# A change to a kernel

A Trainium2 kernel in raw Bass. Each change is traced through the code before it is run; then its result is given, and at the end why.

## The inputs

From the reference program:

~~~python
kernel_name = 'mk_flamingo_gated_d1_seqx_r8_f0e491'
~~~

The reference program's inputs, by name, type and shape:

~~~text
x: float32 [4, 256, 256]
ctx_512: float32 [4, 256, 64]
g_xattn: float32 [1]
g_ffn: float32 [1]
L0_xattn_q_norm_w: float32 [256]
L0_xattn_k_norm_w: float32 [64]
L0_xattn_w_out: float32 [256, 256]
L0_ffn_wq: float32 [256, 2048]
L0_ffn_bq: float32 [2048]
L0_ffn_wk: float32 [256, 2048]
L0_ffn_bk: float32 [2048]
L0_ffn_wv: float32 [256, 2048]
L0_ffn_bv: float32 [2048]
L0_ffn_wo: float32 [2048, 256]
L0_ffn_bo: float32 [256]
L0_ffn_ln1_w: float32 [256]
L0_ffn_ln1_b: float32 [256]
L0_ffn_ln2_w: float32 [256]
L0_ffn_ln2_b: float32 [256]
L0_ffn_w_gate: float32 [256, 4]
L0_ffn_we1: float32 [4, 256, 256]
L0_ffn_be1: float32 [4, 256]
L0_ffn_we2: float32 [4, 256, 256]
L0_ffn_be2: float32 [4, 256]
~~~

## The kernel

This version passes the check below. Parts that the changes do not touch are left out, as marked.

~~~python
from contextlib import ExitStack
import numpy as np
import concourse.bass as bass
from concourse import mybir
F32 = mybir.dt.float32
F32R = mybir.dt.float32r
BF16 = mybir.dt.bfloat16
I32 = mybir.dt.int32
ALU = mybir.AluOpType
ACT = mybir.ActivationFunctionType
AX = mybir.AxisListType
P = 128
B, S, D = 4, 256, 256
NT = B * S // P
KT = D // P
XH, XG, XD = 16, 4, 16
XS = 8
XP = 12
VP, VZ = 128, 96
H, HD = 16, 128
NP = H // 2
U = 2 * B
NU = NP * U
LEAD = 6
E, I, IT = 4, 256, 2
NE = E * IT
WE_CUT = (KT * E * I + NE * D) // NP
BIG = 1e30
EPS = 1e-5
RSQRT_SEED = 1597463007.0
C_ID, C_MASK, C_XCOS, C_XSIN, C_RCOSQ, C_RSINQ, C_RCOSK, C_RSINK, C_TIE = 0, 128, 384, 416, 448, 704, 960, 1216, 1472
C_END = 1488
B_BQ, B_BK, B_L1W, B_L1B, B_L2W, B_L2B, B_BE1, B_END = 0, 16, 32, 34, 36, 38, 40, 48
R_QW, R_KW, R_BO, R_GX, R_GF, R_END = 0, 256, 320, 576, 577, 578
W_Q, W_K, W_V = 0, 1, 2
def build_kernel(nc, x, ctx_in, cst, cols, rows, bv, wqkv, wo, w_out_t, w_gate, be2, we, out):
    with ExitStack() as stack:
        def sb(name, shape, dt=F32):
            return stack.enter_context(nc.sbuf_tensor(name, shape, dt))
        def ps(name, shape=(P, 512), dt=F32):
            return stack.enter_context(nc.psum_tensor(name, list(shape), dt))
        def sem(name):
            return stack.enter_context(nc.semaphore(name))
# ... lines 44 to 55 left out
        hL = sb("hL", [P, KT, NT * P], F32R)
# ... lines 57 to 73 left out
        QT = room[:, 0:4 * NT * P].rearrange("p (c n) -> p c n", c=4)
        V = sb("V", [P, NT, 256])
        sm = sb("sm", [P, 2, 384])
        nm = sb("nm", [P, 2, 2])
        rs = sb("rs", [P, 2, 2])
        PR = sb("PR", [P, 2, 512])
        PTs = sb("PTs", [P, 2, 512])
# ... lines 81 to 89 left out
        we2L = weL[:, 2048:4096].rearrange("p (e n) -> p e n", e=NE)
        G = sb("G", [P, 2, 512])
        GH = o_parts[:, :, :].rearrange("p m (k n) -> p m k n", k=IT)
        GL = qk_parts[:, :, :].rearrange("p m (k n) -> p m k n", k=IT)
        gate = sb("gate", [P, 512])
        combT = sb("combT", [E, NT, P])
        qn = sb("qn", [P, 2, D])
        kpack = V[:, :, :].rearrange("p t n -> p (t n)").bitcast(BF16).rearrange("p (n s d) -> p n s d", s=XS, d=XD)
        qpack = sb("qpack", [P, 2, 2, 8, XS, XD], BF16)
        kT = sb("kT", [P, B, XG, 256], BF16)
        qT = qk_room[:, :, :].rearrange("p a n -> p (a n)").bitcast(BF16).rearrange("p (x t h n) -> p x t h n", x=2, t=2, h=8)
        v_slots = room[:, VZ:VZ + NT * XG * VP].rearrange("p (n d) -> p n d", d=VP)
        oT = V[:, 0:2, :]
        WC = sb("WC", [P, 2, 2, P])
        WS = sb("WS", [P, 2, 2, P])
        qf, qf2, qr = G[:, 0, 0:256], G[:, 0, 256:512], G[:, 1, 0:256]
        on = sb("on", [P, 2, D])
        onT = sb("onT", [P, KT, 2, P])
        nxm = sb("nxm", [P, 2, 4])
        rden = sb("rden", [P, 2, 2, 4])
        WKC = sb("WKC", [P, 2, 64])
        WKS = sb("WKS", [P, 2, 64])
        kf = yacc[:, 0:2, :].rearrange("p t n -> p (t n)").rearrange("p (t n) -> p t n", t=NT)
        kf2 = yacc[:, 2:4, :].rearrange("p t n -> p (t n)").rearrange("p (t n) -> p t n", t=NT)
        kr = yacc[:, 4:6, :].rearrange("p t n -> p (t n)").rearrange("p (t n) -> p t n", t=NT)
        nh = sb("nh", [P, 2, D])
        hT = sm[:, :, :].rearrange("p a n -> p (a n)")[:, 0:512].rearrange("p (k n) -> p k n", k=KT)
        bank = [ps(f"bank{n}") for n in range(8)]
        S_B = bank[0:2]
        PT_B = bank[2:4]
        O_B = bank[4:6]
        M_B = bank[6:8]
        ident = cst_sb[:, C_ID:C_ID + P]
        ident_bf = bf_sb[:, 0:P]
        mask_bf = bf_sb[:, P:2 * P]
        names = """d_x0 d_x1 d_x2 d_x3 d_ctx d_cst d_rope d_cols d_rows d_bv d_wout d_small d_wqkv d_wo d_we d_sw0 d_sw1 d_out
        bf_ready dve_seq pool_seq ssk_done wtab_ready va_ready qn_ready q_parts qpack_ready kpack_ready
        m6_pe m7_pe m6_free m7_free s_pe s_max s_exp pt_pe pt_copy_act pt_copy_dve pv_pe oT_ready o_pe o_done tanh_done
        nh_ready yacc_init hT_ready hH_ready h_ready we_half we_ready
        wqk_ready wqk_half wqk_bias wv_ready wv_half wo_ready wo_half b_recip c_gmax c_gexp c_gdiff chunk_pe chunk_f chunk_cos chunk_sw rope_done
        b_s b_max b_exp b_norm b_pt b_ptcopy b_pv b_oH b_oL b_wo b_yadd v_pe v_ready
        c_nh c_tr c_hT c_hH c_h c_logit c_comb c_combT_pe c_combT c_be c_init c_mid c_gelu c_gH c_gL c_exp_pe c_acc c_fin"""
        s = {n: sem(n) for n in names.split()}
        def wait(eng, name, value):
            eng.wait_ge(s[name], value)
        x_v = x.rearrange("b (t p) d -> p (b t) d", p=P)
        ctx_v = ctx_in.rearrange("b (t p) d -> p (b t) d", p=P)
        out_v = out.rearrange("b (t p) d -> p (b t) d", p=P)
        def piece(k):
            g, j = divmod(k, 3)
            return (g, 0, [4 * g + n for n in range(4)]) if j == 0 else (g, 1, [4 * g + 2 * (j - 1) + n for n in range(2)])
# ... lines 141 to 148 left out
        NPX = XP * B
        def copied_by_act(p):
            return p % 3 != 0
        def copier(p):
            by_act = [copied_by_act(n) for n in range(p + 1)]
            return ("pt_copy_act", sum(by_act)) if by_act[p] else ("pt_copy_dve", p + 1 - sum(by_act))
        def steps(eng, step, peeled=1):
            for j in range(U):
                step(0, j)
            with eng.Fori(1, NP - peeled) as i:
                for j in range(U):
                    step(i, j)
            for i in range(NP - peeled, NP):
                for j in range(U):
                    step(i, j)
            for j in range(4):
                step(NP, j)
        def unit(i, j, lag):
            if not isinstance(i, int):
                return True
            return 0 <= U * i + j - lag < NU
        def chunk_at(j):
            return (j + LEAD) % 4, (j + LEAD) // 4 % 2
        def v_event(i, j):
            return j % 2 == 1 and (not isinstance(i, int) or (i < NP and 2 < B * i + (j + 3) // 2 < B * NP))
        def pt_copy(eng, p):
            eng.wait_ge(s["pt_pe"], p + 1)
            if p >= 2:
                eng.wait_ge(s["pv_pe"], p - 1)
            copy = eng.tensor_copy if eng is nc.vector else eng.copy
            copy(PTs[:, p % 2, :], PT_B[p % 2][:, :]).then_inc(s[copier(p)[0]], 1)
        h2T = qk_room[:, :, :].rearrange("p a n -> p (a n)").rearrange("p (k n) -> p k n", k=KT)
        second_nh = (nh, on)
        def output_bank(m):
            return bank[5 if isinstance(m, int) and m == NU // 2 - 1 else 7]
        def out_bank(m, hf):
            return bank[(6, 2)[m % 2] + hf]
# ... lines 186 to 207 left out
            def swap(n, q):
                sp.wait_ge(s["chunk_f"], n + 1)
                sp.dma_start(qk_sw[0:64, q, :], qk_f[64:128, q, :]).then_inc(s[f"d_sw{q}"], 16)
                sp.dma_start(qk_sw[64:128, q, :], qk_f[0:64, q, :]).then_inc(s[f"d_sw{q}"], 16)
            for n in range(LEAD):
                swap(n, n % 2)
            def step(i, j):
                if unit(i, j, -LEAD):
                    swap(U * i + j + LEAD, j % 2)
# ... lines 217 to 222 left out
        def _(pool):
            seq = [0]
            def link(ins):
                seq[0] += 1
                ins.then_inc(s["pool_seq"], 1)
                pool.wait_ge(s["pool_seq"], seq[0])
# ... lines 229 to 233 left out
                def table(col, heads):
                    return cst_sb[:, col + t * XD:col + (t + 1) * XD].unsqueeze(1).to_broadcast([P, heads, XD])
# ... lines 236 to 275 left out
            def low_qk(c, p):
                r, k = divmod(c, 2)
                col = B_BQ + 16 * k + 2 * p + r
                pool.tensor_copy(qk_bias[:, c:c + 1], cols_sb[:, bass.ds(col, 1)]).then_inc(s["wqk_bias"], 1)
                pool.wait_ge(s["wqk_half"], 4 * p + c + 1)
                pool.tensor_tensor(wqkL[:, c], stg[:, k, :, r * HD:(r + 1) * HD], wqkH[:, c].bitcast(F32),
                                   ALU.subtract).then_inc(s["wqk_ready"], 1)
            def low_v(p):
                pool.wait_ge(s["wv_half"], p + 1)
                pool.tensor_tensor(wvL[:, :, :], stg[:, W_V, :, :], wvH[:, :, :].bitcast(F32), ALU.subtract).then_inc(s["wv_ready"], 1)
            def low_o(p):
                pool.wait_ge(s["wo_half"], p + 1)
                pool.tensor_tensor(woL[:, :, :], stgo[:, :, :], woH[:, :, :].bitcast(F32), ALU.subtract).then_inc(s["wo_ready"], 1)
            prep(0, 0)
            prep(0, 1)
            pool.wait_ge(s["d_ctx"], 16)
            for b in range(B):
                if b == 0:
                    pool.wait_ge(s["va_ready"], 1)
                pool.tensor_copy(v_slots[:, 2 * XG * b:2 * XG * (b + 1), 0:XD], ctx_sb[:, 2 * b:2 * b + 2, :].rearrange("p t (g d) -> p (t g) d", d=XD)).then_inc(s["va_ready"], 1)
            prep(1, 0)
            prep(1, 1)
# ... lines 298 to 303 left out
            for c in range(4):
                r, k = divmod(c, 2)
                pool.tensor_copy(wqkH[:, c], stg[:, k, :, r * HD:(r + 1) * HD]).then_inc(s["wqk_half"], 1)
                low_qk(c, 0)
            pool.tensor_copy(wvH[:, :, :], stg[:, W_V, :, :]).then_inc(s["wv_half"], 1)
# ... lines 309 to 312 left out
            def hidden_low(b):
                pool.wait_ge(s["hH_ready"], b + 1)
                cut = slice(256 * b, 256 * (b + 1))
                pool.tensor_tensor(hL[:, :, cut], hT[:, :, :], hH[:, :, cut].bitcast(F32), ALU.subtract).then_inc(s["h_ready"], 1)
                pool.wait_ge(s["nh_ready"], b + 1)
                y = yacc[:, 2 * b:2 * b + 2, :]
                pool.tensor_tensor(y, y, rows_sb[:, R_BO:R_BO + D].unsqueeze(1).to_broadcast([P, 2, D]), ALU.add).then_inc(s["yacc_init"], 1)
            def rope_sin(sw_count, q, k):
                pool.wait_ge(s[f"d_sw{q}"], sw_count)
                col = C_RSINK if k else C_RSINQ
                v = qk_sw[:, q, :].rearrange("p (b t) -> p b t", b=2)
                pool.tensor_tensor(v, v, cst_sb[:, col:col + 256].unsqueeze(1).to_broadcast([P, 2, 256]), ALU.mult).then_inc(s["chunk_sw"], 1)
            for b in range(B - 1):
                hidden_low(b)
            pool.wait_ge(s["d_rope"], 16)
            for n in range(LEAD):
                rope_sin(32 * (n // 2 + 1), n % 2, n % 2)
                if n == 1:
                    hidden_low(B - 1)
            def step(i, j):
                more = not (isinstance(i, int) and i >= NP - 1)
                if more and j < 4:
                    low_qk(j, i + 1)
                if j == 3 and not (isinstance(i, int) and (i == 0 or i >= NP)):
                    low_o(i)
                if more and j == 4:
                    low_v(i + 1)
                if j == 7 and not (isinstance(i, int) and i >= NP):
                    pool.wait_ge(s["we_half"], i + 1)
                    cut = bass.ds(WE_CUT * i, WE_CUT)
                    pool.tensor_tensor(weL[:, cut], stge[:, :], weH[:, cut].bitcast(F32), ALU.subtract).then_inc(s["we_ready"], 1)
                if unit(i, j, -LEAD):
                    rope_sin(32 * (4 * i + (j + LEAD) // 2 + 1), j % 2, j % 2)
            steps(pool, step)
            def hidden_low2(b):
                pool.wait_ge(s["c_hH"], b + 1)
                cut = slice(256 * b, 256 * (b + 1))
                pool.tensor_tensor(hL[:, :, cut], h2T[:, :, cut], hH[:, :, cut].bitcast(F32), ALU.subtract).then_inc(s["c_h"], 1)
            def middle_low(n):
                pool.wait_ge(s["c_gH"], n + 1)
                pool.tensor_tensor(GL[:, (n // 2) % 2, n % 2, :], G[:, n % 2, :], GH[:, (n // 2) % 2, n % 2, :].bitcast(F32),
                                   ALU.subtract).then_inc(s["c_gL"], 1)
            hidden_low2(0)
            hidden_low2(1)
# ... lines 357 to 361 left out
        def _(act):
# ... lines 363 to 370 left out
            def q_evac(b, X, t):
                n = m6["Q", b, X, t]
                act.wait_ge(s["m6_pe"], n + 1)
                act.activation(qT[:, X, t, :, :].rearrange("p h n -> p (h n)"), bank_bf[0][:, :], ACT.Copy).then_inc(s["m6_free"], 1)
            def o_evac(b):
                act.wait_ge(s["m6_pe"], m6["OT", b] + 1)
                act.activation(onT[:, :, :, :].rearrange("p k t n -> p (k t n)"), bank[6][:, :], ACT.Copy).then_inc(s["m6_free"], 1)
            def h_high(b):
                act.wait_ge(s["hT_ready"], b + 1)
                act.activation(hH[:, :, 256 * b:256 * (b + 1)], hT[:, :, :], ACT.Copy).then_inc(s["hH_ready"], 1)
            def oT_evac(m):
                act.wait_ge(s["pv_pe"], 3 * m + 3)
                if m >= 2:
                    act.wait_ge(s["o_pe"], m - 1)
                act.activation(oT[:, m % 2, :], bank[4][:, 0:256], ACT.Copy).then_inc(s["oT_ready"], 1)
            q_evac(0, 0, 0)
            q_evac(0, 0, 1)
# ... lines 388 to 415 left out
            o_evac(B - 1)
            def chunk_out(n, q, c, guard):
                act.wait_ge(s["chunk_pe"], n + 1)
                if guard:
                    act.wait_ge(s["rope_done"], n - 1)
                act.activation(qk_f[:, q, :], O_B[q][:, :], ACT.Identity, bias=qk_bias[:, c:c + 1]).then_inc(s["chunk_f"], 1)
            act.wait_ge(s["wqk_bias"], 4)
            for n in range(LEAD):
                if n == 3:
                    h_high(B - 1)
                chunk_out(n, n % 2, n % 4, n >= 2)
            def step(i, j):
                T = U * i + j
                q = j % 2
                more = not (isinstance(i, int) and i >= NP - 1)
                if unit(i, j, 0):
                    act.wait_ge(s["b_max"], T + 1)
                    if unit(i, j, 2):
                        act.wait_ge(s["b_pt"], T - 1)
                    for t in range(2):
                        a, e = ((0, P), (P, 3 * P))[t]
                        ins = act.activation(PR[:, q, a:e], sm[:, q, a:e], ACT.Exp, bias=nm[:, q, t:t + 1], scale=-1.0,
                                             accum_out=rs[:, q, t:t + 1])
                        ins.then_inc(s["b_exp"], 1)
                if unit(i, j, -LEAD):
                    if 2 <= j < 6:
                        act.wait_ge(s["wqk_bias"], 4 * (i + 1) + j - 2 + 1)
                    chunk_out(T + LEAD, q, chunk_at(j)[0], True)
                if unit(i, j, 1):
                    act.wait_ge(s["b_pt"], T)
                    if unit(i, j, 3):
                        act.wait_ge(s["b_pv"], T - 2)
                    act.activation(PTs[:, 1 - q, 0:384], bank[2][:, 0:384], ACT.Copy).then_inc(s["b_ptcopy"], 1)
                if unit(i, j, 2):
                    act.wait_ge(s["b_pv"], T - 1)
                    if unit(i, j, 6):
                        act.wait_ge(s["b_wo"], 4 * i + (j - 2) // 2 - 1)
                    act.activation(oH[:, ((j - 2) // 2) % 2, q, :], bank[3][:, 0:256], ACT.Copy).then_inc(s["b_oH"], 1)
                if more and j < 4:
                    if j == 0:
                        act.wait_ge(s["d_wqkv"], 16 * (i + 2))
                    r, k = divmod(j, 2)
                    act.activation(wqkH[:, j], stg[:, k, :, r * HD:(r + 1) * HD], ACT.Copy).then_inc(s["wqk_half"], 1)
                if j == 3 and not (isinstance(i, int) and (i == 0 or i >= NP)):
                    act.wait_ge(s["d_wo"], 16 * (i + 1))
                    act.wait_ge(s["b_wo"], 4 * i)
                    act.activation(woH[:, :, :], stgo[:, :, :], ACT.Copy).then_inc(s["wo_half"], 1)
                if more and j == 4:
                    act.wait_ge(s["v_pe"], 4 * i + 4)
                    act.activation(wvH[:, :, :], stg[:, W_V, :, :], ACT.Copy).then_inc(s["wv_half"], 1)
                if j == 0 and not (isinstance(i, int) and (i == 0 or i >= NP)):
                    act.wait_ge(s["we_ready"], i)
                    act.dma_start(stge[:, :], we[bass.ds(i, 1)].rearrange("a p n -> (a p) n")).then_inc(s["d_we"], 16)
                if j == 5 and not (isinstance(i, int) and (i == 0 or i >= NP - 1)):
                    act.wait_ge(s["wo_ready"], i + 1)
                    act.dma_start(stgo[:, :, :], wo[bass.ds(i + 1, 1)].rearrange("a p w n -> (a p) w n")).then_inc(s["d_wo"], 16)
                if j == 6 and not (isinstance(i, int) and i >= NP):
                    act.wait_ge(s["d_we"], 16 * (i + 1))
                    act.activation(weH[:, bass.ds(WE_CUT * i, WE_CUT)], stge[:, :], ACT.Copy).then_inc(s["we_half"], 1)
                if j == 6 and not (isinstance(i, int) and i >= NP - 2):
                    act.wait_ge(s["wqk_ready"], 4 * (i + 2))
                    act.wait_ge(s["wv_ready"], i + 2)
                    act.dma_start(stg[:, :, :, :], wqkv[bass.ds(i + 2, 1)].rearrange("a p w k n -> (a p) w k n")).then_inc(s["d_wqkv"], 16)
            steps(act, step, 2)
            def hidden_high2(b):
                act.wait_ge(s["c_hT"], b + 1)
                act.activation(hH[:, :, 256 * b:256 * (b + 1)], h2T[:, :, 256 * b:256 * (b + 1)], ACT.Copy).then_inc(s["c_hH"], 1)
            hidden_high2(0)
            hidden_high2(1)
            act.wait_ge(s["b_wo"], NU // 2)
            for n in range(2 * NE):
                if n in (2, 4):
# ... lines 488 to 504 left out
        def _(dve):
            seq = [0]
            def link(ins):
                seq[0] += 1
                ins.then_inc(s["dve_seq"], 1)
                dve.wait_ge(s["dve_seq"], seq[0])
            def rsqrt_seed(v, y, t):
                link(dve.tensor_scalar(t.bitcast(I32), v.bitcast(I32), 1, None, ALU.logical_shift_right))
                link(dve.tensor_scalar(y.bitcast(I32), t.bitcast(I32), -1.0, RSQRT_SEED, ALU.mult, ALU.add))
            def rsqrt_step(v, y, t):
                link(dve.scalar_tensor_tensor(t, y, -0.5, y, ALU.mult, ALU.mult))
                link(dve.tensor_tensor(t, t, v, ALU.mult))
                link(dve.scalar_tensor_tensor(y, t, 1.5, y, ALU.add, ALU.mult))
            def rsqrt(v, y, t):
                rsqrt_seed(v, y, t)
                for _ in range(3):
                    rsqrt_step(v, y, t)
# ... lines 522 to 524 left out
            SM = lambda a, n: small[:, a:a + n]
            q_scale = lambda n: 32 + n if n < 2 else 54 + n
            def stats(first, last):
                for t in range(first, last):
                    if t % 2 == 0:
                        dve.wait_ge(s[f"d_x{t // 2}"], 16)
                    ins = dve.bn_stats(bnst[:, t, :], x_sb[:, t, :])
                link(ins)
                for t in range(first, last):
                    ins = dve.bn_aggr(mv[:, t, :], bnst[:, t, :])
                link(ins)
# ... lines 536 to 540 left out
            def norm_q(b):
                if b:
                    dve.wait_ge(s["q_parts"], 2 * b)
                for t in range(2):
                    n = 2 * b + t
                    ins = dve.tensor_scalar(qn[:, t, :], x_sb[:, n, :], mv[:, n, 0:1], small[:, q_scale(n):q_scale(n) + 1], ALU.subtract, ALU.mult)
                ins.then_inc(s["qn_ready"], 1)
# ... lines 548 to 570 left out
            def pack(b, X):
                dve.wait_ge(s["q_parts"], 2 * b + X + 1)
                v = qpack[:, X, :, :, :, :].rearrange("p t h s d -> p (t h) s d")
                dve.tensor_copy(v[:, :, 1, :], v[:, :, 0, :])
                dve.tensor_copy(v[:, :, 2, :], v[:, :, 0, :])
                dve.tensor_copy(v[:, :, 4, :], v[:, :, 3, :])
                dve.tensor_copy(v[:, :, 5, :], v[:, :, 3, :])
                dve.tensor_copy(v[:, :, 7, :], v[:, :, 6, :]).then_inc(s["qpack_ready"], 1)
            def k_out(b):
                dve.wait_ge(s["m7_pe"], m7["K", b] + 1)
                dve.tensor_copy(kT[:, b, :, :].rearrange("p g n -> p (g n)"), bank_bf[1][:, :]).then_inc(s["m7_free"], 1)
# ... lines 582 to 591 left out
            def norm_out(m):
                b, g = divmod(m, XG)
                dve.wait_ge(s["o_pe"], m + 1)
                if g == 0 and b:
                    dve.wait_ge(s["m6_pe"], m6["OT", b - 1] + 1)
                o = bank[5][:, 0:256].rearrange("p (t h d) -> p t h d", t=2, h=4)
                r = rden[:, m % 2, :, :]
                dve.reciprocal(r.unsqueeze(3), o[:, :, :, XD:XD + 1]).then_inc(s["o_done"], 1)
                dve.wait_ge(s["o_done"], 2 * m + 1)
                ins = dve.tensor_tensor(on[:, :, 64 * g:64 * (g + 1)].rearrange("p t (h d) -> p t h d", d=XD), o[:, :, :, 0:XD],
                                        r.unsqueeze(3).to_broadcast([P, 2, 4, XD]), ALU.mult)
                ins.then_inc(s["o_done"], 1)
            def residual(b, phase):
                v, y, w = SM(112, 4), SM(116, 4), SM(120, 4)
                xb = x_sb[:, 2 * b:2 * b + 2, :]
                if phase == 0:
                    dve.wait_ge(s["m7_pe"], m7["PJ", b] + 1)
                    dve.wait_ge(s["tanh_done"], 1)
                    ins = dve.scalar_tensor_tensor(xb.rearrange("p t n -> p (t n)"), bank[7][:, :], small[:, 96:97],
                                                   xb.rearrange("p t n -> p (t n)"), ALU.mult, ALU.add)
                    ins.then_inc(s["m7_free"], 1)
                if phase == 1:
                    dve.wait_ge(s["m7_free"], m7["PJ", b] + 1)
                    for t in range(2):
                        ins = dve.bn_stats(bnst[:, t, :], x_sb[:, 2 * b + t, :])
                    link(ins)
                    for t in range(2):
                        ins = dve.bn_aggr(mv[:, 2 * b + t, :], bnst[:, t, :])
                    link(ins)
                if phase == 2:
                    dve.tensor_scalar(v[:, 0:2], mv[:, 2 * b:2 * b + 2, 1], EPS, None, ALU.add)
                    link(dve.tensor_scalar(v[:, 2:4], mv[:, 2 * b:2 * b + 2, 1], 1.0 + EPS, EPS * EPS, ALU.mult, ALU.add))
                    rsqrt_seed(v, y, w)
                if 3 <= phase <= 5:
                    rsqrt_step(v, y, w)
                if phase == 5:
                    for t in range(2):
                        n = 2 * b + t
                        ins = dve.tensor_scalar(yacc[:, n, :], x_sb[:, n, :], mv[:, n, 0:1], y[:, t:t + 1], ALU.subtract, ALU.mult)
                    if b:
                        dve.wait_ge(s["m7_pe"], m7["NT", b - 1] + 1)
                    for t in range(2):
                        n = 2 * b + t
                        ins = dve.tensor_scalar(nh[:, t, :], x_sb[:, n, :], mv[:, n, 0:1], y[:, 2 + t:3 + t], ALU.subtract, ALU.mult)
                    ins.then_inc(s["nh_ready"], 1)
            def affine(b, dst, bank_n, w, bias):
                for k in range(KT):
                    ins = dve.tensor_scalar(dst[:, k, :], bank[bank_n][:, 256 * k:256 * (k + 1)], cols_sb[:, w + k:w + k + 1],
                                            cols_sb[:, bias + k:bias + k + 1], ALU.mult, ALU.add)
                return ins
            def hidden_t(b):
                dve.wait_ge(s["m7_pe"], m7["NT", b] + 1)
                if b == 0:
                    dve.wait_ge(s["d_cols"], 16)
                else:
                    dve.wait_ge(s["h_ready"], b)
                ins = affine(b, hT, 7, B_L1W, B_L1B)
                ins.then_inc(s["m7_free"], 1)
                dve.wait_ge(s["m7_free"], m7["NT", b] + 1)
                dve.memset(small[:, 110:111], 0.0).then_inc(s["hT_ready"], 1)
# ... lines 652 to 683 left out
            def rope_cos(n, q, c, cols_):
                dve.wait_ge(s["chunk_f"], n + 1)
                col = C_RCOSK if c % 2 else C_RCOSQ
                dve.tensor_tensor(QT[:, c, cols_].rearrange("p (b t) -> p b t", b=2), qk_f[:, q, :].rearrange("p (b t) -> p b t", b=2),
                                  cst_sb[:, col:col + 256].unsqueeze(1).to_broadcast([P, 2, 256]), ALU.mult).then_inc(s["chunk_cos"], 1)
            def rope_add(n, q, c, cols_):
                dve.wait_ge(s["chunk_sw"], n + 1)
                dve.wait_ge(s["chunk_cos"], n + 1)
                dve.tensor_tensor(QT[:, c, cols_], QT[:, c, cols_], qk_sw[:, q, :], ALU.add).then_inc(s["rope_done"], 1)
            def v_out(m, b, p):
                dve.wait_ge(s["v_pe"], m + 1)
                bias = bv_sb[:, bass.ds(256 * p, 256)].unsqueeze(1).to_broadcast([P, 2, 256])
                dve.tensor_tensor(V[:, 2 * b:2 * b + 2, :], bank[6][:, :].rearrange("p (t n) -> p t n", t=2), bias, ALU.add).then_inc(s["v_ready"], 1)
            groups = (slice(0, 512), slice(512, 1024))
            dve.wait_ge(s["d_bv"], 16)
            dve.wait_ge(s["d_rope"], 16)
            residual(B - 1, 0)
            residual(B - 1, 1)
            rope_cos(0, 0, 0, groups[0])
            v_out(0, 0, 0)
            for phase in (2, 3, 4, 5):
                residual(B - 1, phase)
            rope_cos(1, 1, 1, groups[0])
            rope_add(0, 0, 0, groups[0])
            hidden_t(B - 1)
            rope_add(1, 1, 1, groups[0])
            v_out(1, 1, 0)
            rope_cos(2, 0, 2, groups[0])
            rope_add(2, 0, 2, groups[0])
            v_out(2, 2, 0)
            rope_cos(3, 1, 3, groups[0])
            rope_add(3, 1, 3, groups[0])
            for n in range(4, LEAD):
                rope_cos(n, n % 2, n % 4, groups[1])
            dve.wait_ge(s["h_ready"], B)
            dve.wait_ge(s["yacc_init"], B)
            def second_norm(b, phase, batches=1):
                n = 2 * batches
                v, y, w = SM(100, n), SM(104, n), SM(108, n)
                if phase == 0:
                    dve.wait_ge(s["b_yadd"], NU // 2 - B + b + batches)
                    for t in range(n):
                        ins = dve.bn_stats(bnst[:, t, :], yacc[:, 2 * b + t, :])
# ... lines 727 to 743 left out
            def second_t(b):
                dve.wait_ge(s["c_tr"], b + 1)
                affine(b, h2T[:, :, 256 * b:256 * (b + 1)], 4, B_L2W, B_L2B).then_inc(s["c_hT"], 1)
            def o_low(T, j):
                dve.wait_ge(s["b_oH"], T - 1)
                h = oH[:, ((j - 2) // 2) % 2, j % 2, :]
                dve.tensor_tensor(oL[:, ((j - 2) // 2) % 2, j % 2, :], bank[3][:, 0:256], h.bitcast(F32), ALU.subtract).then_inc(s["b_oL"], 1)
            extra = {61: [(0, 0), (0, 1)], 62: [(0, 2), (0, 3)], 63: [(0, 4), (0, 5)],
                     64: [(1, 0), (1, 1)], 65: [(0, -1), (1, 2), (1, 3), (1, 4), (1, 5)], 66: [(1, -1)]}
            def step(i, j):
                T = U * i + j
                q = j % 2
                if unit(i, j, 0):
                    dve.wait_ge(s["b_s"], T + 1)
                    if unit(i, j, 2):
                        dve.wait_ge(s["b_exp"], 2 * (T - 1))
                    dve.memset(small[:, 111:112], 0.0)
                    dve.tensor_tensor_reduce(sm[:, q, 0:P], S_B[q][:, 0:P], cst_sb[:, C_MASK + P:C_MASK + 256], 1.0, 3e38,
                                             ALU.add, ALU.min, nm[:, q, 0:1])
                    dve.tensor_tensor_reduce(sm[:, q, P:3 * P], S_B[q][:, P:3 * P], cst_sb[:, C_MASK:C_MASK + 256], 1.0, 3e38,
                                             ALU.add, ALU.min, nm[:, q, 1:2]).then_inc(s["b_max"], 1)
                if unit(i, j, -4):
                    rope_add(T + 4, q, j % 4, groups[(j + 4) // 4 % 2])
                last = isinstance(i, int) and i == NP
                if unit(i, j, 2) and last:
                    o_low(T, j)
                if last:
                    for b, phase in extra.get(T, []):
                        second_t(b) if phase < 0 else second_norm(b, phase)
                m = (j + 2) // 2
                if j % 2 == 0 and (not isinstance(i, int) or (2 < B * i + m < B * NP)):
                    v_out(B * i + m, m % B, i + m // B)
                if j % 2 == 1 and unit(i, j, 5):
                    m = (j - 5) // 2
                    dve.wait_ge(s["b_wo"], B * i + m + 1)
                    b = m % B
                    y = yacc[:, 2 * b:2 * b + 2, :].rearrange("p t n -> p (t n)")
                    dve.tensor_tensor(y, y, output_bank(B * i + m)[:, :], ALU.add).then_inc(s["b_yadd"], 1)
                if unit(i, j, 0):
                    dve.wait_ge(s["b_exp"], 2 * (T + 1))
                    dve.reciprocal(rs[:, q, :], rs[:, q, :]).then_inc(s["b_recip"], 1)
                    dve.wait_ge(s["b_recip"], T + 1)
                    dve.tensor_scalar(PR[:, q, 0:P], PR[:, q, 0:P], rs[:, q, 0:1], None, ALU.mult)
                    dve.tensor_scalar(PR[:, q, P:3 * P], PR[:, q, P:3 * P], rs[:, q, 1:2], None, ALU.mult).then_inc(s["b_norm"], 1)
                if unit(i, j, -LEAD):
                    c, g = chunk_at(j)
                    rope_cos(T + LEAD, q, c, groups[g])
                if unit(i, j, 2) and not last:
                    o_low(T, j)
                for b, phase in extra.get(T, []) if isinstance(i, int) and not last else []:
                    second_t(b) if phase < 0 else second_norm(b, phase)
            steps(dve, step)
            for phase in range(6):
                second_norm(2, phase, 2)
# ... lines 798 to 803 left out
            link(dve.tensor_reduce(Gt(96, 8), V3(0), AX.X, ALU.max))
            dve.tensor_tensor(V3(32), V3(0), Gt(96, 8).unsqueeze(2).to_broadcast([P, NT, E]), ALU.subtract).then_inc(s["c_gmax"], 1)
            dve.wait_ge(s["c_gexp"], 1)
            link(dve.tensor_reduce(Gt(104, 8), V3(64), AX.X, ALU.add))
# ... lines 808 to 827 left out
            link(dve.tensor_reduce(Gt(384, 8), V3(216), AX.X, ALU.add))
            dve.tensor_tensor(Gt(392, 8), Gt(384, 8), Gt(376, 8), ALU.subtract).then_inc(s["c_gdiff"], 1)
            dve.wait_ge(s["c_gexp"], 2)
            link(dve.tensor_scalar(Gt(248, 8), Gt(400, 8), 1.0, None, ALU.add))
# ... lines 832 to 862 left out
        def _(pe):
# ... lines 864 to 866 left out
            def k_turn(b):
                if b:
                    pe.wait_ge(s["m7_free"], b)
                for g in range(XG):
                    for t in range(2):
                        ins = pe.transpose(bank_bf[1][:, (2 * g + t) * P:(2 * g + t + 1) * P],
                                           kpack[:, (2 * b + t) * XG + g, :, :].rearrange("p s d -> p (s d)"), ident_bf)
                ins.then_inc(s["m7_pe"], 1)
            def q_turn(b, X, t):
                n = m6["Q", b, X, t]
                pe.wait_ge(s["qpack_ready"], 2 * b + X + 1)
                if n:
                    pe.wait_ge(s["m6_free"], n)
                for h in range(8):
                    ins = pe.transpose(bank_bf[0][:, h * P:(h + 1) * P], qpack[:, X, t, h, :, :].rearrange("p s d -> p (s d)"), ident_bf)
                ins.then_inc(s["m6_pe"], 1)
            def out_turn(b):
                n = m6["OT", b]
                pe.wait_ge(s["o_done"], 2 * XG * (b + 1))
                pe.wait_ge(s["m6_free"], n)
                for k in range(KT):
                    for t in range(2):
                        ins = pe.transpose(bank[6][:, (2 * k + t) * P:(2 * k + t + 1) * P], on[:, t, k * P:(k + 1) * P], ident)
                ins.then_inc(s["m6_pe"], 1)
            def out_project(b):
                n = m7["PJ", b]
                pe.wait_ge(s["m6_free"], m6["OT", b] + 1)
                pe.wait_ge(s["m7_free"], n)
                if b == 0:
                    pe.wait_ge(s["d_wout"], 16)
                for t in range(2):
                    for k in range(KT):
                        ins = pe.matmul(bank[7][:, 256 * t:256 * (t + 1)], onT[:, k, t, :], w_out_sb[:, k, :], start=(k == 0), stop=(k == 1))
                ins.then_inc(s["m7_pe"], 1)
            def norm_turn(b):
                n = m7["NT", b]
                pe.wait_ge(s["nh_ready"], b + 1)
                pe.wait_ge(s["m7_free"], n)
                for k in range(KT):
                    for t in range(2):
                        ins = pe.transpose(bank[7][:, (2 * k + t) * P:(2 * k + t + 1) * P], nh[:, t, k * P:(k + 1) * P], ident)
                ins.then_inc(s["m7_pe"], 1)
# ... lines 909 to 921 left out
            def x_turn(p):
                pe.wait_ge(s["s_exp"], p + 1)
                if p >= 2:
                    pe.wait_ge(s[copier(p - 2)[0]], copier(p - 2)[1])
                for n in range(4):
                    ins = pe.transpose(PT_B[p % 2][:, n * P:(n + 1) * P], PR[:, p % 2, n * P:(n + 1) * P], ident)
                ins.then_inc(s["pt_pe"], 1)
# ... lines 929 to 944 left out
            def o_turn(m):
                pe.wait_ge(s["oT_ready"], m + 1)
                if m:
                    pe.wait_ge(s["o_done"], 2 * m)
                for t in range(2):
                    ins = pe.transpose(bank[5][:, t * P:(t + 1) * P], oT[:, m % 2, t * P:(t + 1) * P], ident)
                ins.then_inc(s["o_pe"], 1)
# ... lines 952 to 957 left out
            for p in range(NPX + 3):
# ... lines 959 to 975 left out
                if p >= 3:
                    x_values(p - 3)
            def three(outp, pairs):
                n = 3 * len(pairs)
                m = 0
                for (aH, aL), (bH, bL) in pairs:
                    for l, r in ((aH, bL), (aL, bH), (aH, bH)):
                        ins = pe.matmul(outp, l, r, start=(m == 0), stop=(m == n - 1))
                        m += 1
                return ins
            def project_qk(n, q, c, g, guard):
                if guard:
                    pe.wait_ge(s["chunk_f"], n - 1)
                cut = slice(512 * g, 512 * (g + 1))
                three(O_B[q][:, :], [((wqkH[:, c, k, :], wqkL[:, c, k, :]), (hH[:, k, cut], hL[:, k, cut])) for k in range(KT)]).then_inc(s["chunk_pe"], 1)
            def project_v(m, b, guard):
                if guard:
                    pe.wait_ge(s["v_ready"], m)
                for t in range(2):
                    cut = slice((2 * b + t) * P, (2 * b + t + 1) * P)
                    ins = three(bank[6][:, 256 * t:256 * (t + 1)], [((hH[:, k, cut], hL[:, k, cut]), (wvH[:, k, :], wvL[:, k, :])) for k in range(KT)])
                ins.then_inc(s["v_pe"], 1)
            pe.wait_ge(s["h_ready"], 2)
            pe.wait_ge(s["wqk_ready"], 4)
            pe.wait_ge(s["oT_ready"], NPX // 3)
# ... lines 1001 to 1012 left out
            def scores(i, j):
                T = U * i + j
                b, r = j // 2, j % 2
                pe.wait_ge(s["rope_done"], U * i + 4 * (j // 4) + 2 * r + 2)
                if unit(i, j, 2):
                    pe.wait_ge(s["b_max"], T - 1)
                kt_ = QT[:, 2 * r + 1, 256 * b:256 * (b + 1)]
                pe.matmul(S_B[j % 2][:, 0:P], QT[:, 2 * r, 256 * b:256 * b + P], kt_[:, 0:P], start=True, stop=True)
                pe.matmul(S_B[j % 2][:, P:3 * P], QT[:, 2 * r, 256 * b + P:256 * (b + 1)], kt_, start=True, stop=True).then_inc(s["b_s"], 1)
            project_v(2, 2, True)
            scores(0, 0)
            pe.wait_ge(s["m7_free"], len(M7))
            pe.wait_ge(s["h_ready"], B)
            for n in range(4, LEAD):
                project_qk(n, n % 2, n % 4, 1, True)
            def step(i, j):
                T = U * i + j
                q = j % 2
                early = isinstance(i, int) and (T == 0 or T > NU - LEAD)
                if unit(i, j, 0) and not early:
                    scores(i, j)
                if isinstance(i, int) and NU - LEAD <= T < NU - 1:
                    scores(*divmod(T + 1, U))
                if unit(i, j, -LEAD):
                    if 2 <= j < 6:
                        pe.wait_ge(s["wqk_ready"], 4 * (i + 1) + j - 2 + 1)
                    c, g = chunk_at(j)
                    project_qk(T + LEAD, q, c, g, True)
                if unit(i, j, 1):
                    pe.wait_ge(s["b_norm"], T)
                    if unit(i, j, 2):
                        pe.wait_ge(s["b_ptcopy"], T - 1)
                    for n in range(3):
                        ins = pe.transpose(bank[2][:, n * P:(n + 1) * P], PR[:, 1 - q, n * P:(n + 1) * P], ident)
                    ins.then_inc(s["b_pt"], 1)
                if unit(i, j, 2):
                    u = (j - 2) % U
                    b, r = u // 2, u % 2
                    pe.wait_ge(s["b_ptcopy"], T - 1)
                    pe.wait_ge(s["v_ready"], 4 * i + (j - 2) // 2 + 1)
                    if unit(i, j, 3):
                        pe.wait_ge(s["b_oL"], T - 2)
                    pe.matmul(bank[3][:, 0:256], V[:, 2 * b, r * HD:(r + 1) * HD], PTs[:, q, 0:256], start=True, stop=False)
                    pe.matmul(bank[3][:, P:256], V[:, 2 * b + 1, r * HD:(r + 1) * HD], PTs[:, q, 256:384], start=False, stop=True).then_inc(s["b_pv"], 1)
                if v_event(i, j):
                    m = (j + 3) // 2
                    pe.wait_ge(s["wv_ready"], i + m // B + 1)
                    project_v(B * i + m, m % B, True)
                if j % 2 == 0 and unit(i, j, 4):
                    mo = (j - 4) // 2
                    pe.wait_ge(s["b_oL"], 8 * i + 2 * mo + 2)
                    pe.wait_ge(s["wo_ready"], i + mo // 4 + 1)
                    if not (isinstance(i, int) and (i == 0 and mo == 0 or B * i + mo == NU // 2 - 1)):
                        pe.wait_ge(s["b_yadd"], 4 * i + mo)
                    for t in range(2):
                        ins = three(output_bank(B * i + mo)[:, 256 * t:256 * (t + 1)],
                                    [((oH[:, mo % 2, r, t * P:(t + 1) * P], oL[:, mo % 2, r, t * P:(t + 1) * P]), (woH[:, r, :], woL[:, r, :])) for r in range(2)])
                    ins.then_inc(s["b_wo"], 1)
            def second_turn(b):
                pe.wait_ge(s["c_nh"], b + 1)
                if b:
                    pe.wait_ge(s["c_hT"], b)
                for k in range(KT):
                    for t in range(2):
                        ins = pe.transpose(bank[4][:, (2 * k + t) * P:(2 * k + t + 1) * P], second_nh[b % 2][:, t, k * P:(k + 1) * P], ident)
                ins.then_inc(s["c_tr"], 1)
            def step_and_turns(i, j):
                step(i, j)
                if isinstance(i, int) and i == NP and j in (1, 3):
                    second_turn(j // 2)
            steps(pe, step_and_turns)
            def middle_part(n, first, size):
                c, m = divmod(n, NE)
                cut = slice(512 * c + first, 512 * c + first + size)
                return three(bank[n % 2][:, first:first + size],
                             [((we1H[:, k, m * P:(m + 1) * P], we1L[:, k, m * P:(m + 1) * P]), (hH[:, k, cut], hL[:, k, cut])) for k in range(KT)])
            def middle(n):
                if n >= 2:
                    pe.wait_ge(s["c_gelu"], n - 1)
                if n == NE:
                    pe.wait_ge(s["c_h"], B)
                middle_part(n, 0, 512).then_inc(s["c_mid"], 1)
            def expert_out(m):
                c, e = divmod(m, E)
                pe.wait_ge(s["c_gL"], 2 * m + 2)
                if m < 2:
                    pe.wait_ge(s["b_yadd"], NU // 2)
                for hf in range(2):
                    if m >= 2:
# ... lines 1102 to 1151 left out
    def angles(width):
        inv = f(1.0) / f(10000.0) ** (np.arange(0, width, 2, dtype=f) / f(width))
        a = np.arange(S, dtype=f)[:, None] * inv[None, :].astype(f)
        return np.cos(a).astype(f), np.sin(a).astype(f)
# ... lines 1156 to 1160 left out
    scale = f(-1.0 / np.sqrt(HD))
# ... lines 1162 to 1168 left out
def kernel(**inputs):
# ... lines 1170 to 1173 left out
    def kxn(m, n):
        return m.reshape(n, P, *m.shape[1:]).swapaxes(0, 1)
    def col(v):
        return v.reshape(-1, P).T
    def pairs(m):
        return m.reshape(KT, P, NP, 256).transpose(2, 1, 0, 3)
# ... lines 1180 to 1198 left out
    for name, v in arrays.items():
        args.append(nc.dram_tensor(name, v.shape, mybir.dt.from_np(v.dtype), kind="ExternalInput").ap())
    args.append(nc.dram_tensor("out_y", (B, S, D), F32, kind="ExternalOutput").ap())
# ... lines 1202 to 1205 left out
~~~

## The check

Each version is built for the chip and then run in the instruction-level simulator with its race detector on. The run must end, and the outputs must be finite and agree with the reference within bounds. A version can fail by a data race, a semaphore race, a deadlock, NaN or inf, wrong values, a read of memory that it has not written, or a refusal by the build. The simulator fills memory that was never written with NaN and refuses most reads of bytes that still belong to an earlier tile. The race detector takes semaphore waits and drains, with what follows from them, as order. Queue order serves between TensorE's matmuls and transposes, except in the row-tile case below; on another engine it does not order a compute instruction's write after an earlier compute instruction's read, whatever the distance. It also counts as data races, when nothing orders them, two engines on one PSUM bank and 32-partition quadrant, reads included; two matmuls from different row tiles of one tiling mode into one bank and quadrant; and two Pool instructions in which different Q7 cores both read or both write the same 16 partitions, the cores being counted from each operand's start partition. A wait on an engine's compute instruction covers its earlier compute instructions. Most reads of SBUF or PSUM bytes last written under another tensor's name are refused, padding included.

## Change 1, to the kernel above

~~~diff
--- before.py
+++ after.py
@@ -93,27 +93,34 @@
         GL = qk_parts[:, :, :].rearrange("p m (k n) -> p m k n", k=IT)
         gate = sb("gate", [P, 512])
         combT = sb("combT", [E, NT, P])
-        qn = sb("qn", [P, 2, D])
         kpack = V[:, :, :].rearrange("p t n -> p (t n)").bitcast(BF16).rearrange("p (n s d) -> p n s d", s=XS, d=XD)
-        qpack = sb("qpack", [P, 2, 2, 8, XS, XD], BF16)
-        kT = sb("kT", [P, B, XG, 256], BF16)
         qT = qk_room[:, :, :].rearrange("p a n -> p (a n)").bitcast(BF16).rearrange("p (x t h n) -> p x t h n", x=2, t=2, h=8)
         v_slots = room[:, VZ:VZ + NT * XG * VP].rearrange("p (n d) -> p n d", d=VP)
         oT = V[:, 0:2, :]
-        WC = sb("WC", [P, 2, 2, P])
-        WS = sb("WS", [P, 2, 2, P])
         qf, qf2, qr = G[:, 0, 0:256], G[:, 0, 256:512], G[:, 1, 0:256]
         on = sb("on", [P, 2, D])
         onT = sb("onT", [P, KT, 2, P])
         nxm = sb("nxm", [P, 2, 4])
         rden = sb("rden", [P, 2, 2, 4])
-        WKC = sb("WKC", [P, 2, 64])
-        WKS = sb("WKS", [P, 2, 64])
         kf = yacc[:, 0:2, :].rearrange("p t n -> p (t n)").rearrange("p (t n) -> p t n", t=NT)
         kf2 = yacc[:, 2:4, :].rearrange("p t n -> p (t n)").rearrange("p (t n) -> p t n", t=NT)
         kr = yacc[:, 4:6, :].rearrange("p t n -> p (t n)").rearrange("p (t n) -> p t n", t=NT)
         nh = sb("nh", [P, 2, D])
         hT = sm[:, :, :].rearrange("p a n -> p (a n)")[:, 0:512].rearrange("p (k n) -> p k n", k=KT)
+        with ExitStack() as early:
+            def early_sb(name, shape, dt=F32):
+                return early.enter_context(nc.sbuf_tensor(name, shape, dt))
+            kT = early_sb("kT", [P, B, XG, 256], BF16)
+            qpack = early_sb("qpack", [P, 2, 2, 8, XS, XD], BF16)
+            WC = early_sb("WC", [P, 2, 2, P])
+            WS = early_sb("WS", [P, 2, 2, P])
+            qn = early_sb("qn", [P, 2, D])
+            WKC = early_sb("WKC", [P, 2, 64])
+            WKS = early_sb("WKS", [P, 2, 64])
+        VH = sb("VH", [P, NT, 256], F32R)
+        VL = sb("VL", [P, NT, 256], F32R)
+        PTH = sb("PTH", [P, 2, 384], F32R)
+        PTL = sb("PTL", [P, 2, 384], F32R)
         bank = [ps(f"bank{n}") for n in range(8)]
         S_B = bank[0:2]
         PT_B = bank[2:4]
@@ -127,7 +134,7 @@
         m6_pe m7_pe m6_free m7_free s_pe s_max s_exp pt_pe pt_copy_act pt_copy_dve pv_pe oT_ready o_pe o_done tanh_done
         nh_ready yacc_init hT_ready hH_ready h_ready we_half we_ready
         wqk_ready wqk_half wqk_bias wv_ready wv_half wo_ready wo_half b_recip c_gmax c_gexp c_gdiff chunk_pe chunk_f chunk_cos chunk_sw rope_done
-        b_s b_max b_exp b_norm b_pt b_ptcopy b_pv b_oH b_oL b_wo b_yadd v_pe v_ready
+        b_s b_max b_exp b_norm b_pt b_ptH b_ptL b_pv b_oH b_oL b_wo b_yadd v_pe v_ready vH_ready v_split
         c_nh c_tr c_hT c_hH c_h c_logit c_comb c_combT_pe c_combT c_be c_init c_mid c_gelu c_gH c_gL c_exp_pe c_acc c_fin"""
         s = {n: sem(n) for n in names.split()}
         def wait(eng, name, value):
@@ -324,13 +331,24 @@
                 pool.tensor_tensor(v, v, cst_sb[:, col:col + 256].unsqueeze(1).to_broadcast([P, 2, 256]), ALU.mult).then_inc(s["chunk_sw"], 1)
             for b in range(B - 1):
                 hidden_low(b)
+            def v_low(m, b):
+                pool.wait_ge(s["vH_ready"], m + 1)
+                t = slice(2 * b, 2 * b + 2)
+                pool.tensor_tensor(VL[:, t, :], V[:, t, :], VH[:, t, :].bitcast(F32), ALU.subtract).then_inc(s["v_split"], 1)
             pool.wait_ge(s["d_rope"], 16)
             for n in range(LEAD):
                 rope_sin(32 * (n // 2 + 1), n % 2, n % 2)
                 if n == 1:
                     hidden_low(B - 1)
+                if n == 3:
+                    v_low(0, 0)
+                    v_low(1, 1)
+            v_low(2, 2)
             def step(i, j):
                 more = not (isinstance(i, int) and i >= NP - 1)
+                m = (j + 1) // 2
+                if j % 2 == 1 and (not isinstance(i, int) or 2 < B * i + m < B * NP):
+                    v_low(B * i + m, m % B)
                 if more and j < 4:
                     low_qk(j, i + 1)
                 if j == 3 and not (isinstance(i, int) and (i == 0 or i >= NP)):
@@ -419,11 +437,18 @@
                 if guard:
                     act.wait_ge(s["rope_done"], n - 1)
                 act.activation(qk_f[:, q, :], O_B[q][:, :], ACT.Identity, bias=qk_bias[:, c:c + 1]).then_inc(s["chunk_f"], 1)
+            def v_high(m, b):
+                act.wait_ge(s["v_ready"], m + 1)
+                act.activation(VH[:, 2 * b:2 * b + 2, :], V[:, 2 * b:2 * b + 2, :], ACT.Copy).then_inc(s["vH_ready"], 1)
             act.wait_ge(s["wqk_bias"], 4)
             for n in range(LEAD):
                 if n == 3:
                     h_high(B - 1)
                 chunk_out(n, n % 2, n % 4, n >= 2)
+                if n == 3:
+                    v_high(0, 0)
+                    v_high(1, 1)
+            v_high(2, 2)
             def step(i, j):
                 T = U * i + j
                 q = j % 2
@@ -441,16 +466,23 @@
                     if 2 <= j < 6:
                         act.wait_ge(s["wqk_bias"], 4 * (i + 1) + j - 2 + 1)
                     chunk_out(T + LEAD, q, chunk_at(j)[0], True)
+                if unit(i, j, 0):
+                    act.wait_ge(s["b_recip"], T + 1)
+                    act.activation(PR[:, q, 0:P], PR[:, q, 0:P], ACT.Identity, scale=rs[:, q, 0:1])
+                    act.activation(PR[:, q, P:3 * P], PR[:, q, P:3 * P], ACT.Identity, scale=rs[:, q, 1:2]).then_inc(s["b_norm"], 1)
                 if unit(i, j, 1):
                     act.wait_ge(s["b_pt"], T)
                     if unit(i, j, 3):
                         act.wait_ge(s["b_pv"], T - 2)
-                    act.activation(PTs[:, 1 - q, 0:384], bank[2][:, 0:384], ACT.Copy).then_inc(s["b_ptcopy"], 1)
+                    act.activation(PTH[:, 1 - q, :], bank[2][:, 0:384], ACT.Copy).then_inc(s["b_ptH"], 1)
                 if unit(i, j, 2):
                     act.wait_ge(s["b_pv"], T - 1)
                     if unit(i, j, 6):
                         act.wait_ge(s["b_wo"], 4 * i + (j - 2) // 2 - 1)
                     act.activation(oH[:, ((j - 2) // 2) % 2, q, :], bank[3][:, 0:256], ACT.Copy).then_inc(s["b_oH"], 1)
+                m = (j + 2) // 2
+                if j % 2 == 0 and (not isinstance(i, int) or 2 < B * i + m < B * NP):
+                    v_high(B * i + m, m % B)
                 if more and j < 4:
                     if j == 0:
                         act.wait_ge(s["d_wqkv"], 16 * (i + 2))
@@ -704,10 +736,10 @@
             for phase in (2, 3, 4, 5):
                 residual(B - 1, phase)
             rope_cos(1, 1, 1, groups[0])
+            v_out(1, 1, 0)
             rope_add(0, 0, 0, groups[0])
             hidden_t(B - 1)
             rope_add(1, 1, 1, groups[0])
-            v_out(1, 1, 0)
             rope_cos(2, 0, 2, groups[0])
             rope_add(2, 0, 2, groups[0])
             v_out(2, 2, 0)
@@ -748,6 +780,9 @@
                 dve.wait_ge(s["b_oH"], T - 1)
                 h = oH[:, ((j - 2) // 2) % 2, j % 2, :]
                 dve.tensor_tensor(oL[:, ((j - 2) // 2) % 2, j % 2, :], bank[3][:, 0:256], h.bitcast(F32), ALU.subtract).then_inc(s["b_oL"], 1)
+            def p_low(T, q):
+                dve.wait_ge(s["b_ptH"], T)
+                dve.tensor_tensor(PTL[:, 1 - q, :], bank[2][:, 0:384], PTH[:, 1 - q, :].bitcast(F32), ALU.subtract).then_inc(s["b_ptL"], 1)
             extra = {61: [(0, 0), (0, 1)], 62: [(0, 2), (0, 3)], 63: [(0, 4), (0, 5)],
                      64: [(1, 0), (1, 1)], 65: [(0, -1), (1, 2), (1, 3), (1, 4), (1, 5)], 66: [(1, -1)]}
             def step(i, j):
@@ -765,6 +800,8 @@
                 if unit(i, j, -4):
                     rope_add(T + 4, q, j % 4, groups[(j + 4) // 4 % 2])
                 last = isinstance(i, int) and i == NP
+                if unit(i, j, 1) and last:
+                    p_low(T, q)
                 if unit(i, j, 2) and last:
                     o_low(T, j)
                 if last:
@@ -782,12 +819,11 @@
                 if unit(i, j, 0):
                     dve.wait_ge(s["b_exp"], 2 * (T + 1))
                     dve.reciprocal(rs[:, q, :], rs[:, q, :]).then_inc(s["b_recip"], 1)
-                    dve.wait_ge(s["b_recip"], T + 1)
-                    dve.tensor_scalar(PR[:, q, 0:P], PR[:, q, 0:P], rs[:, q, 0:1], None, ALU.mult)
-                    dve.tensor_scalar(PR[:, q, P:3 * P], PR[:, q, P:3 * P], rs[:, q, 1:2], None, ALU.mult).then_inc(s["b_norm"], 1)
                 if unit(i, j, -LEAD):
                     c, g = chunk_at(j)
                     rope_cos(T + LEAD, q, c, groups[g])
+                if unit(i, j, 1) and not last:
+                    p_low(T, q)
                 if unit(i, j, 2) and not last:
                     o_low(T, j)
                 for b, phase in extra.get(T, []) if isinstance(i, int) and not last else []:
@@ -1041,19 +1077,23 @@
                 if unit(i, j, 1):
                     pe.wait_ge(s["b_norm"], T)
                     if unit(i, j, 2):
-                        pe.wait_ge(s["b_ptcopy"], T - 1)
+                        pe.wait_ge(s["b_ptL"], T - 1)
                     for n in range(3):
                         ins = pe.transpose(bank[2][:, n * P:(n + 1) * P], PR[:, 1 - q, n * P:(n + 1) * P], ident)
                     ins.then_inc(s["b_pt"], 1)
                 if unit(i, j, 2):
                     u = (j - 2) % U
                     b, r = u // 2, u % 2
-                    pe.wait_ge(s["b_ptcopy"], T - 1)
-                    pe.wait_ge(s["v_ready"], 4 * i + (j - 2) // 2 + 1)
+                    pe.wait_ge(s["b_ptL"], T - 1)
+                    pe.wait_ge(s["v_split"], 4 * i + (j - 2) // 2 + 1)
                     if unit(i, j, 3):
                         pe.wait_ge(s["b_oL"], T - 2)
-                    pe.matmul(bank[3][:, 0:256], V[:, 2 * b, r * HD:(r + 1) * HD], PTs[:, q, 0:256], start=True, stop=False)
-                    pe.matmul(bank[3][:, P:256], V[:, 2 * b + 1, r * HD:(r + 1) * HD], PTs[:, q, 256:384], start=False, stop=True).then_inc(s["b_pv"], 1)
+                    cut = slice(r * HD, (r + 1) * HD)
+                    for t, c, outp in ((0, slice(0, 256), bank[3][:, 0:256]), (1, slice(256, 384), bank[3][:, P:256])):
+                        for v, p in ((VH, PTL), (VL, PTH), (VH, PTH)):
+                            ins = pe.matmul(outp, v[:, 2 * b + t, cut], p[:, q, c], start=(t == 0 and p is PTL),
+                                            stop=(t == 1 and v is VH and p is PTH))
+                    ins.then_inc(s["b_pv"], 1)
                 if v_event(i, j):
                     m = (j + 3) // 2
                     pe.wait_ge(s["wv_ready"], i + m // B + 1)
~~~

### Trace

1. Inventory, in diff order.
   - Allocation: `qn, qpack, kT, WC, WS, WKC, WKS` move into a nested stack `early` that closes. `VH, VL, PTH, PTL` (F32R) follow it.
   - Names: `b_ptcopy` becomes `b_ptH` and `b_ptL`. `vH_ready` and `v_split` are added.
   - Pool: `v_low` for indices 0, 1, 2 in the prologue, then at odd j.
   - ACT: `v_high` in the prologue and at even j. PR is scaled in place with `rs`. The bank 2 copy goes to `PTH`.
   - DVE: `v_out(1,1,0)` moves ahead of `rope_add(0)`. `p_low` is added; the two PR multiplies and the `b_recip` wait go.
   - PE: waits on `b_ptL` and `v_split`; six F32R matmuls go into bank 3.

2. Space. XG = 4, so `kT` is 4·4·256·2 = 8192 B and `qpack` 2·2·8·8·16·2 = 8192 B. `WC`, `WS` and `qn` take 2048 B each, `WKC` and `WKS` 512 B each. The early sum is 23552 B. The new sum is 8192 + 8192 + 3072 + 3072 = 22528 B, which fits in what was freed, so the peak does not grow if freed bytes are reused in stack order. In that order VH covers kT, VL covers qpack, PTH covers WC and part of WS, and PTL covers the rest of WS and qn.

3. Can VH be written while kT is still needed? The first write is `v_high(0, 0)`, behind `v_ready` ≥ 1, from `v_out(0)`, behind `v_pe` ≥ 1. PE issues `project_v` after the whole cross-attention loop, so its reads of kT and qpack are covered. VL follows `vH_ready`. For WC, WS and qn, Pool's last `prep` precedes its `wqk_bias` increments, and ACT waits for 4 of those before any PTH write; DVE reaches PTL only after `h_ready` ≥ B from Pool. All early users lie behind waits.

4. First reads under the new names. PE reads `VH[:, 2b+t]` after `v_split`, which follows `vH_ready`. PTH and PTL are written over all 384 columns before `b_ptL`. Nothing is read under a stale name.

5. V indices. ACT at even j handles 4i+(j+2)//2: i=0 gives 3 at j=4 and 4 at j=6 (1 and 2 are refused by `2 <`); i=1 gives 5 to 8; i=7 gives 29, 30, 31 and refuses 32. Pool at odd j handles 4i+(j+1)//2, the same list one step later. With 0, 1, 2 in the prologue, all 32 appear once and in order. PE at step T needs index (T−2)//2; at T=12 that is 5 with `v_split` ≥ 6, and Pool did index 5 at T=9.

6. V reuse. `v_out(k)` overwrites V bytes that `v_high(k−4)` and `v_low(k−4)` read. For k=5, DVE waits `v_pe` ≥ 6, from PE step 9 (j=1, m=2). By then PE has issued the PV of units 2 and 3 (steps 4 and 5), each behind `v_split` ≥ 2. That orders ACT's and Pool's reads of V, Pool's read of VH, and PE's reads of VH and VL before the new writes.

7. PR and rs. ACT writes PR and `rs` with exp, then reads them in the Identity pair. Queue order would not suffice, but `b_recip` ≥ T+1 comes from a reciprocal that waited `b_exp` ≥ 2(T+1), so the chain through DVE covers it. Exp at T+2 waits `b_pt` ≥ T+1, whose transposes waited `b_norm` ≥ T+1; that covers ACT's own earlier reads of `rs[:, q]` as well. An fp32 [P,1] scale operand is legal on ScalarE: the Trainium skill, in "ScalarE: Activation LUTs", allows a per-partition pointer scale.

8. Bank 2. At step T the transposes wait `b_ptL` ≥ T−1. ACT copies after `b_pt` ≥ T; DVE subtracts after `b_ptH` ≥ T and posts `b_ptL` = T. PE, ACT and DVE use the bank in turn, with no overlap. PTH slot 1−q was last used by unit T−3: ACT waits `b_pv` ≥ T−2, and that PV waited `b_ptL` ≥ T−2, so DVE's read is also over. DVE's PTL write inherits this through `b_ptH`.

9. Bank 3 flags. The order is VH·PTL, VL·PTH, VH·PTH for t=0 over columns 0:256, then the same for t=1 over 128:256. `start` holds only for t=0 with PTL, the first; `stop` only for the last. One bit clear, then accumulation, as "PSUM — Partial Sum Buffer" in the Trainium skill requires. The contraction is V tile 0 with P columns 0:256 (row tile 0 then 1) and V tile 1 with 256:384, unchanged. The omitted low·low term is tiny.

10. Does ACT's wait on `b_recip` close a cycle? At T=20, DVE before its reciprocal needs `b_s` 21, `rope_add(24)` (chunk 24 left ACT at step 18), and `v_out` with PE's step 19 product. PE through step 19 and `scores(20)` needs `b_norm` ≤ 19 and `b_ptL` ≤ 18. All lie in earlier steps. ACT then waits `b_pt` ≥ 20, which needs `b_norm` 20 from ACT step 19 and `b_ptL` 19. DVE's `rope_cos(26)` needs the chunk ACT emits before its scaling. `p_low(20)` follows ACT step 20, and nothing there waits on it. Pool at T=21 waits only for ACT's step 20 `v_high`. No cycle.

11. Prologue with the moved `v_out(1)`. It needs `v_pe` 2. The PE lines before `project_v(2)` are partly left out; qk chunks 2 and 3 would need only `chunk_f` 1 and 2, which ACT gives unguarded. A fresh norm turn needs `nh_ready` 4, posted earlier on DVE. The first wait on `rope_done`, in `scores(0, 0)`, and chunk 4 come after `project_v(2)`. ACT's `v_high(0)` and `v_high(1)` need `v_ready` 2, before which DVE needs only chunks 0 and 1. Pool's `v_low(0)` follows `rope_sin(3)`, whose chunk 3 precedes `v_high` on ACT. It drains.

12. Tail. At T=64, `p_low(64)` waits `b_ptH` 64, from `b_norm` 64 at ACT step 63. PV of unit 63 runs at T=65 with `b_ptL` ≥ 64. The later `second_t` follows both low parts. expert_out is partly left out, but its `b_yadd` wait stands after the last read of banks 2 and 3.

13. Weighing. No ordering fault, miscount or illegal operand was found. What remains is the builder's treatment of handles after `early` closes, of the default bias of Identity, and the unseen PE prologue lines. The riskiest new access is ACT's write of VH over kT's bytes, closed by `act.wait_ge(s["v_ready"], m + 1)`. The forecast is a pass.

Verdict before the run: it passes the check (chance of passing: 85 in 100).

### Result

The version failed with a data race.

~~~text
RaceCondition: Single-core race (core 0)
READ(hL) without proper synchronization with prior op WRITE(hL) which is Pool instruction #138, but this READ is only synchronized with Pool instructions through #136.
Prior Instruction I-397 :  PL TensorTensor wait:S[hH_ready]>=3 out=[dt.float32r@hL_set+512:[[2048, 128], [1024, 2], [1, 256]]] in=[dt.float32@sm_set:[[768, 128], [1, 512]], dt.float32@hH_set+512:[[2048, 128], [1024, 2], [1, 256]]] op=AluOpType.subtract  update:S[h_ready]++1
Current Instruction I-4528 :  PE Matmult out=[dt.float32@bank6_set:[[512, 128], [1, 256]]] in=[dt.float32r@wvH_set:[[512, 128], [1, 256]], dt.float32r@hL_set+512:[[2048, 128], [1, 128]]] start_tensor_calc=False stop_tensor_calc=False tile_size=(128, 128) tile_position=(0, 0) 
~~~

## Trying a fix

The message sets Pool's TensorTensor I-397, the subtract that fills `hL` columns 512:768 behind `hH_ready` >= 3, against PE's matmul I-4528 into bank6, which reads `hL` from column 512. That is `hidden_low(2)` against `project_v(2, 2, True)`. PE is synchronized with Pool only through #136, and the write is #138. The printed PE wait is `h_ready` >= 2, which covers batches 0 and 1. The third count used to arrive through DVE: `hidden_t(B - 1)` waits for `h_ready` >= 3 and stood before `v_out(1, 1, 0)`, whose `v_ready` 2 is the guard of `project_v(2, ...)`. The change moved `v_out(1, 1, 0)` ahead of `hidden_t(B - 1)`, so that guard no longer carries it. PE needs its own wait for three counts. Placed at the reader, it keeps the moved line. Later `hL` readers follow `h_ready` >= B, and `scores` waits on `rope_done` directly.

~~~diff
--- before.py
+++ after.py
@@ -1056,4 +1056,5 @@
                 pe.matmul(S_B[j % 2][:, 0:P], QT[:, 2 * r, 256 * b:256 * b + P], kt_[:, 0:P], start=True, stop=True)
                 pe.matmul(S_B[j % 2][:, P:3 * P], QT[:, 2 * r, 256 * b + P:256 * (b + 1)], kt_, start=True, stop=True).then_inc(s["b_s"], 1)
+            pe.wait_ge(s["h_ready"], 3)
             project_v(2, 2, True)
             scores(0, 0)
~~~

The third `h_ready` increment belongs to `hidden_low(2)`, which itself waited for `hH_ready` 3, so one wait orders both halves of batch 2 before PE reads them. The old order already implied this wait at the same place, and Pool posts it before any `v_low`, so a new cycle is unlikely. No count or space changes. The remaining risk is a second fault hidden so far: the default bias of Identity, or the left-out prologue lines. Chance of passing: 82 in 100.

The patched version passed the check.

The run confirms that ordering PE behind the third `h_ready` cures the race, and that no further fault stops the check; the patched version was not run on a chip. The wait covers just the batch that `project_v(2, 2, True)` reads, so it adds no more order than is needed. Putting `v_out(1, 1, 0)` back behind `hidden_t(B - 1)` would also serve, but undoes the move.

## Why change 1 failed

PE may read `hL` only behind a wait that covers Pool's write of those columns, directly or through a chain of waits on other engines. The rule comes from the check, and the Trainium skill's big-picture page says that engines synchronize only through semaphores, so on a chip PE could multiply stale `hL`. Before the change, `rope_add(0, ...)` protected these lines as well: its wait for `chunk_sw` ≥ 1 is met by `rope_sin`, which Pool issues after `hidden_low(2)`. How often timing would show the fault is not known.

The trace in hindsight. Step 11 is the one that failed. It took up "the moved `v_out(1)`" only as a deadlock question and concluded "It drains". It never asked which waits had stood before that `v_ready` increment and who relied on them. The diff and the printed prologue showed both, and the next printed PE wait on `h_ready`, for B, comes only after `scores(0, 0)`. Step 13's "No ordering fault" repeats the omission.

Step 6 has a wrong count. PE's j=1 event at i=1 computes index 4+2=6; index 5, which posts `v_pe` 6, comes at T=7. By then PE has issued the PV of units 2 and 3 at steps 4 and 5, so its conclusion stands, and the patched version passed with those lines unchanged.

Step 10 says that Pool at T=21 "waits only for ACT's step 20 `v_high`". That holds for the added `v_low` wait alone: `rope_sin` in the same step also waits on `d_sw1`, for a swap that follows ACT's chunk 27 of step 21. That chunk does not depend on this Pool step, so the step's conclusion stands.

To carry over. When an instruction that increments a semaphore is moved earlier on its queue, list the waits it used to stand behind, and check every consumer of that semaphore for data it received only through those waits.
